# A change to a kernel

A Trainium2 kernel in raw Bass. Each change is traced through the code before it is run; then its result is given, and at the end why.

## The inputs

From the reference program:

~~~python
kernel_name = 'mk_early_fusion_d1_tok_img1024_r4_94aa29'
~~~

The reference program's inputs, by name, type and shape:

~~~text
x: float32 [8, 3, 128, 128]
txt: float32 [8, 77, 256]
L0_tok_Wp: float32 [256, 768]
L0_tok_b: float32 [256]
L0_attn_q_w1: float32 [256, 256]
L0_attn_q_b1: float32 [256]
L0_attn_q_w2: float32 [256, 256]
L0_attn_q_b2: float32 [256]
L0_attn_k_w1: float32 [256, 256]
L0_attn_k_b1: float32 [256]
L0_attn_k_w2: float32 [256, 256]
L0_attn_k_b2: float32 [256]
L0_attn_v_w: float32 [256, 256]
L0_attn_v_b: float32 [256]
L0_attn_g_w: float32 [256, 256]
L0_attn_g_b: float32 [256]
L0_attn_p_w: float32 [256, 256]
L0_attn_p_b: float32 [256]
L0_ffn_Wg: float32 [256, 8]
L0_ffn_W1: float32 [8, 256, 352]
L0_ffn_W2: float32 [8, 256, 352]
L0_ffn_W3: float32 [8, 352, 256]
L0_ffn_Ws1: float32 [256, 704]
L0_ffn_Ws2: float32 [256, 704]
L0_ffn_Ws3: float32 [704, 256]
~~~

## The kernel

This version passes the check below. Parts that the changes do not touch are left out, as marked.

~~~python
from contextlib import ExitStack
import concourse.bass as bass
from concourse import mybir
F32 = mybir.dt.float32
F32R = mybir.dt.float32r
U32 = mybir.dt.uint32
ALU = mybir.AluOpType
ACT = mybir.ActivationFunctionType
AX_X = mybir.AxisListType.X
P = 128
B, CH, IMG = 8, 3, 128
PATCH = 16
NP = (IMG // PATCH) ** 2
NT = 77
N = NP + NT
T = B * N
C = 256
KC = C // P
PD = CH * PATCH * PATCH
KP = PD // P
HEADS, HD = 16, 16
SCALE = float(HD) ** -0.5
EPS = 1e-5
E = 8
H = 352
HS = 704
KH = -(-H // P)
# ... lines 28 to 33 stand in the diff
XS = 8
TF = -(-T // P)
LAST = T - (TF - 1) * P
SLOTS = (2 * T + E * (P - 1)) // P
ROW = C + 4
NOBODY = 4096.0
# ... lines 40 to 42 left out
def fused_layer(nc, x, txt, Wp, tok_b, q_w1, q_b1, q_w2, q_b2, k_w1, k_b1, k_w2, k_b2, v_w, v_b,
                g_w, g_b, p_w, p_b, Wg, W1, W2, W3, Ws1, Ws2, Ws3, pos, out):
    h_dram = nc.dram_tensor("h_dram", [T, C], F32, kind="Internal").ap()
    mix_dram = nc.dram_tensor("mix_dram", [B, HEADS * N * HD], F32, kind="Internal").ap()
    slot_dram = nc.dram_tensor("slot_dram", [SLOTS * P, ROW], F32, kind="Internal").ap()
    out2d = out.rearrange("b t c -> (b t) c")
    with ExitStack() as ctx:
        at = [-(-nc.sbuf_base // 32) * 32]
        def place(name, shape, dt=F32, where=None):
            size = 4
            for n in shape[1:]:
                size *= n
            size = -(-size // 32) * 32
            off = at[0] if where is None else where[0]
            t = nc.alloc_sbuf_tensor_at(name, shape, dt, offset=off)
            if where is None:
                at[0] += size
            else:
                where[0] += size
                assert where[0] <= where[1], (name, where)
            return t
        def sem(name):
            return ctx.enter_context(nc.semaphore(name))
        e0 = at[0]
        w12 = place("w12", [P, E, KC, 2 * H])
        w3 = place("w3", [P, E, KH, C])
        under = [e0, at[0]]
        xst = place("xst", [P, CH, PATCH * IMG // 2], where=under)
        xrs = place("xrs", [P, CH, PATCH * IMG // 2], where=under)
        wpn = place("wpn", [P, KC, PD], where=under)
# ... lines 73 to 85 stand in the diff
        ws12 = place("ws12", [P, KC, 2 * HS], where=over)
        x2T = place("x2T", [P, KC, T], where=over)
        sil = place("sil", [P, 2, SW], where=over)
        lg = place("lg", [P, TF, E], where=over)
        lg2 = place("lg2", [P, TF, E], where=over)
        eq = place("eq", [P, TF, E], where=over)
        oh1 = place("oh1", [P, TF, E], where=over)
        oh2 = place("oh2", [P, TF, E], where=over)
        both = place("both", [P, TF, E], where=over)
        assert over[0] >= a0 + E * KH * C * 4
        xn2 = place("xn2", [P, TF, ROW], where=over)
        m1 = place("m1", [P, TF], where=over)
        m2 = place("m2", [P, TF], where=over)
        mx1 = place("mx1", [P, TF], where=over)
        mx2 = place("mx2", [P, TF], where=over)
        dif = place("dif", [P, TF], where=over)
        ex = place("ex", [P, TF], where=over)
        exs = place("exs", [P, TF], where=over)
        cnt = place("cnt", [P, E], where=over)
        cmpt = place("cmpt", [P, E, TF], where=over)
        ntl = place("ntl", [P, E], where=over)
        cume = place("cume", [P, E, E], where=over)
        base = place("base", [P, E], where=over)
        upto = place("upto", [P, E], where=over)
        g0 = at[0]
# ... lines 111 to 123 stand in the diff
        xn = place("xn", [P, TA, C])
        hI = place("hI", [P, TI, C])
        tx = place("tx", [P, B, C])
        over = [n0, at[0]]
# ... lines 128 to 135 stand in the diff
        tokb = place("tokb", [P, C])
        hsT = place("hsT", [P, NCH, KS, SW], where=[hs0, at[0]])
        assert hs0 + KS * SW * 4 <= w0
        over = [hs0, at[0]]
        sl_xTh = place("sl_xTh", [P, 2, C], F32R, where=over)
        sl_xTl = place("sl_xTl", [P, 2, C], F32R, where=over)
        assert over[0] <= hs0 + KS * SW * 4
        sl_s = place("sl_s", [P, 2, H], where=over)
        sl_h = place("sl_h", [P, 2, H], where=over)
        sl_hTh = place("sl_hTh", [P, 2, KH * P], F32R, where=over)
        sl_hTl = place("sl_hTl", [P, 2, KH * P], F32R, where=over)
        sl_y = place("sl_y", [P, 2, C], where=over)
        sl_x = place("sl_x", [P, 2, C])
        xsT = place("xsT", [P, 2, C])
        ident = place("ident", [P, P])
        ones = place("ones", [P, P])
        before = place("before", [P, P])
# ... lines 153 to 156 left out
        cb = place("cb", [P, 3, KC])
# ... lines 158 to 182 left out
        assert at[0] <= nc.sbuf_usable_end, at[0]
        ps = ctx.enter_context(nc.psum_tensor("ps", [P, 8, 512], F32))
        ld_wp, ld_x, ld_tx, ld_wn = sem("ld_wp"), sem("ld_x"), sem("ld_tx"), sem("ld_wn")
        ld_b, ld_ws, ld_we = sem("ld_b"), sem("ld_ws"), sem("ld_we")
        ld_xs = [sem(f"ld_xs{i}") for i in range(TF)]
        ld_hb = sem("ld_hb")
        ld_tail = sem("ld_tail")
        h_out, slot_zero = sem("h_out"), sem("slot_zero")
        mix_out = [sem(f"mix_out{b}") for b in range(B)]
        slot_out, out_init = sem("slot_out"), sem("out_init")
        sl_ld = [sem(f"sl_ld{i}") for i in range(2)]
        sl_add = sem("sl_add")
        k_set, k_ready, k_empty, w3_z = sem("k_set"), sem("k_ready"), sem("k_empty"), sem("w3_z")
# ... lines 196 to 204 stand in the diff
        hb_r, xs_t, xs_c, y_p, h2_r, st2, mv2, sd2, rs2_r, n2, n2_t, n2_c, r_l, lg_r, lg_z = (
            sem(n) for n in ("hb_r", "xs_t", "xs_c", "y_p", "h2_r", "st2", "mv2", "sd2", "rs2_r", "n2",
                             "n2_t", "n2_c", "r_l", "lg_r", "lg_z"))
        rt, rt_both, rt_pre, rt_dif, rt_ex, rt_done, rt_row = (
            sem(n) for n in ("rt", "rt_both", "rt_pre", "rt_dif", "rt_ex", "rt_done", "rt_row"))
        we_h, we_l = sem("we_h"), sem("we_l")
        s_up, s_sil, s_h, s_dn, s_o = (sem(n) for n in ("s_up", "s_sil", "s_h", "s_dn", "s_o"))
        sl_tx, sl_xh, sl_xl, sl_a, sl_b, sl_si, sl_hr, sl_th, sl_hh, sl_hl, sl_yp, sl_yr, sl_d, sl_g = (
            sem(n) for n in ("sl_tx", "sl_xh", "sl_xl", "sl_a", "sl_b", "sl_si", "sl_hr", "sl_th", "sl_hh", "sl_hl",
                             "sl_yp", "sl_yr", "sl_d", "sl_g"))
        block = ctx.enter_context(nc.Block())
        def cols(u):
            if u < TI:
                return P, slice(u * P, (u + 1) * P)
            return NT, slice(B * NP + (u - TI) * NT, B * NP + (u - TI + 1) * NT)
        def tile_of(gp, j):
            return gp if j == 0 else TI + 2 * gp + j - 1
        def last_batch(i):
            return (i * P + rows_of(i) - 1) // N
        def by_row(t, c):
            return t[:, c, :].rearrange("p (r w k) -> p w r k", w=8, k=PATCH)
        def by_patch(t, c):
# ... lines 227 to 232 stand in the diff
        GROUPS = [(2 * k, 2 * k + 1) for k in range(TF // 2)] + [(TF - 1,)]
        TURN2 = (5, 6)
        RANKS = P
        SPLIT0 = len(UPS) - E
        EARLY = 2 * (TI - 1)
# ... lines 238 to 243 stand in the diff
            n = rows_of(i)
            for b in range((i * P) // N, last_batch(i) + 1):
                q.wait_ge(mix_out[b], 32)
            if i >= XS:
                q.wait_ge(xs_t, i - XS + 1)
            q.dma_start(xs[0:n, i % XS, :], mix_rows[i * P:i * P + n, :]).then_inc(ld_xs[i], 16)
        def load_x(q, hf):
            for b in range(B):
# ... lines 252 to 254 left out
        def _(sp_):
            load_x(sp_, 0)
            sp_.dma_start(tx[0:NT, :, :], txt.rearrange("b t c -> t b c")).then_inc(ld_tx, 16)
            for n, w in enumerate((q_w1, k_w1, v_w, g_w, q_w2, k_w2, p_w)):
                sp_.dma_start(wnat[:, n, :, :], w.rearrange("(k p) c -> p k c", p=P)).then_inc(ld_wn, 16)
            sp_.dma_start(wg[:, :, :], Wg.rearrange("(k p) e -> p k e", p=P)).then_inc(ld_wn, 16)
            hv = h_dram.rearrange("(b t) c -> b t c", t=N)
            sp_.dma_start(hv[:, NP:N, :].rearrange("b t c -> b (t c)"), txt.rearrange("b t c -> b (t c)")).then_inc(h_out, 16)
            for i in range(TI):
                sp_.wait_ge(hi_r, i + 1)
                for j in range(2):
                    sp_.dma_start(hv[2 * i + j, 0:NP, :], hI[j * NP:(j + 1) * NP, i, :]).then_inc(h_out, 16)
            sp_.wait_ge(xn_t, 6)
            sp_.wait_ge(h_out, 16 * (1 + B))
            full = HS // P
            sp_.dma_start(ws3[:, 0:full, :], Ws3[0:full * P, :].rearrange("(k p) c -> p k c", p=P)).then_inc(ld_ws, 16)
            sp_.dma_start(ws3[0:HS - full * P, full, :], Ws3[full * P:HS, :]).then_inc(ld_ws, 16)
            sp_.wait_ge(xn_t, 6)
            sp_.dma_start(hb[:, 0:TF - 1, :], h_dram[0:(TF - 1) * P, :].rearrange("(i p) c -> p i c", p=P)).then_inc(ld_hb, 16)
# ... lines 274 to 285 stand in the diff
                v = mix_dram[b].rearrange("(h d n) -> d h n", h=HEADS, n=HD)
                r = (b % 2) * NP
                if b == B - 2:
# ... lines 289 to 294 stand in the diff
                while b % 2 and loaded < TF and last_batch(loaded) <= b:
                    load_rows(sp_, loaded, mix_rows)
                    loaded += 1
            for i in range(TF):
                sp_.wait_ge(s_o, i + 1)
                sp_.dma_start(out2d[i * P:i * P + rows_of(i), :], hb[0:rows_of(i), i, :]).then_inc(out_init, 16)
                if i == 4:
                    sp_.wait_ge(slot_out, 2 * TF * 16)
                    for s in range(2):
                        sp_.dma_start(sl_x[:, s, :], slot_dram[s * P:(s + 1) * P, 0:C]).then_inc(sl_ld[s], 16)
                    sp_.dma_start(tail[:, :, :], slot_dram[:, C:ROW].rearrange("(s p) c -> p s c", p=P)).then_inc(ld_tail, 16)
            def slot_load(s, j):
                sp_.wait_ge(sl_tx, s - 1)
                sp_.dma_start(sl_x[:, j, :], slot_dram[bass.ds(s * P, P), 0:C]).then_inc(sl_ld[j], 16)
            with sp_.Fori(1, SLOTS // 2) as i:
# ... lines 310 to 312 left out
            sp_.wait_ge(out_init, TF * 16)
            sp_.wait_ge(sl_add, SLOTS * 16)
        @block.gpsimd
        def _(pool):
            pool.memset(ident[:, :], 0.0).then_inc(k_set, 1)
# ... lines 318 to 325 left out
            pool.affine_select(out=ident[:, :], in_=ident[:, :], compare_op=ALU.not_equal, fill=1.0, base=0,
# ... lines 327 to 330 left out
                               pattern=[[1, P]], channel_multiplier=-1).then_inc(k_ready, 1)
            pool.affine_select(out=e_lt[:, :, :], in_=e_lt[:, :, :], compare_op=ALU.is_gt, fill=0.0, base=0,
                               pattern=[[1, E], [-1, E]], channel_multiplier=0).then_inc(k_ready, 1)
            bl = blocks[:, :, :].rearrange("p k (b n) -> p (k b) n", n=HD)
            pool.affine_select(out=bl, in_=bl, compare_op=ALU.is_ge, fill=0.0, base=0,
                               pattern=[[0, KC], [-HD, P // HD], [0, HD]], channel_multiplier=1).then_inc(k_set, 1)
# ... lines 337 to 342 stand in the diff
            pool.iota(tile_at[:, :], pattern=[[P, TF]], base=0, channel_multiplier=0, **io).then_inc(k_ready, 1)
            pool.iota(slot_no[:, :], pattern=[[1, SLOTS]], base=0, channel_multiplier=0, **io).then_inc(k_ready, 1)
            pool.iota(tok_no[:, :], pattern=[[P, TF]], base=0, channel_multiplier=1, **io).then_inc(k_ready, 1)
            row = lambda a: a.partition_broadcast(P)
            for j in range(2):
                pool.dma_start(posb[j * NP:(j + 1) * NP, :], pos).then_inc(ld_b, 16)
            pool.dma_start(tokb[:, :], row(tok_b)).then_inc(ld_b, 16)
            for n, w in enumerate((q_b1, k_b1, v_b)):
                pool.dma_start(cb[:, n, :], w.rearrange("(k p) -> p k", p=P), allow_slow_non_contiguous=True).then_inc(ld_b, 16)
            pool.dma_start(gb[:, :], row(g_b)).then_inc(ld_b, 16)
# ... lines 353 to 364 stand in the diff
            pool.wait_ge(ld_b, 16 * BIASES)
# ... lines 366 to 371 stand in the diff
                n = rows_of(i)
                for j in range(2):
                    pool.indirect_dma_start(
                        out=slot_dram, out_offset=bass.IndirectOffsetOnAxis(ap=posu[0:n, j, i:i + 1], axis=0),
                        in_=xn2[0:n, i, :], in_offset=None).then_inc(slot_out, 16)
            pool.wait_ge(out_init, TF * 16)
            pool.wait_ge(sl_g, 2)
            for s in range(SLOTS):
# ... lines 380 to 382 left out
                pool.indirect_dma_start(
                    out=out2d, out_offset=bass.IndirectOffsetOnAxis(ap=idx[:, s:s + 1], axis=0),
                    in_=sl_y[:, s % 2, :], in_offset=None, bounds_check=T - 1, oob_is_err=False,
# ... lines 386 to 388 left out
        def _(act):
            act.dma_start(wpn[:, :, :], Wp.rearrange("(k p) d -> p k d", p=P)).then_inc(ld_wp, 16)
            load_x(act, 1)
            for f in range(3):
                act.wait_ge(wp_t, f + 1)
                act.activation(wpT[:, 2 * f:2 * f + 2, :], ps[:, f, :].rearrange("p (a c) -> p a c", a=2), ACT.Copy).then_inc(wp_c, 1)
            act.wait_ge(ld_x, 32 * B)
            act.activation(by_patch(xrs, 1), by_row(xst, 1), ACT.Copy).then_inc(xr_a, 1)
            act.wait_ge(k_ready, CONSTS)
            act.wait_ge(mv_r, B)
# ... lines 399 to 412 stand in the diff
                r, _c = cols(tile_of(v // 3, v % 3))
                act.wait_ge(sp_y, v + 1)
                if v >= 3:
                    act.wait_ge(sp_q, v - 2)
                act.activation(spa[0:r, v % 3, :], spy[0:r, v % 3, :], ACT.Abs).then_inc(sp_a, 1)
                act.wait_ge(sp_a, v + 1)
                act.activation(spa[0:r, v % 3, :], spa[0:r, v % 3, :], ACT.Exp, scale=-1.0).then_inc(sp_e, 1)
                act.wait_ge(sp_e, v + 1)
                act.activation(spa[0:r, v % 3, :], spa[0:r, v % 3, :], ACT.Ln, bias=1.0).then_inc(sp_l, 1)
            def mix_copy(k):
# ... lines 423 to 425 left out
                n = len(GROUPS[k])
                act.activation(xsT[:, 0:n, :], ps[:, 6, 0:n * C].rearrange("p (a c) -> p a c", c=C), ACT.Copy).then_inc(xs_c, 1)
            for n, (c, w, m) in enumerate(P1):
                if n == 0:
                    act.wait_ge(ld_b, 16 * BIASES)
                if n == len(P1) // NCH:
# ... lines 432 to 439 stand in the diff
            for u in range(TA):
                act.wait_ge(pg_b, u + 1)
                r, _c = cols(u)
                act.activation(g[0:r, u, :], g[0:r, u, :], ACT.Gelu).then_inc(pg_c, 1)
            act.preload_act_table_set("natural_log_exp_and_others")
            for gp in range(TI):
                more = gp + 1 < TI
# ... lines 447 to 453 left out
            def deviations(i0, i1):
                act.wait_ge(mv2, i1)
                act.activation(rs[:, i0:i1], mv[:, i0:i1, 1], ACT.Sqrt, bias=eps[:, 0:1]).then_inc(sd2, 1)
            def x2_copy(i):
                n = rows_of(i)
                act.wait_ge(n2_t, i + 1)
                act.activation(x2T[:, :, i * P:i * P + n], ps[:, TURN2[i % 2], 0:C].rearrange("p (k c) -> p k c", k=KC)[:, :, 0:n],
                               ACT.Copy).then_inc(n2_c, 1)
# ... lines 462 to 468 left out
            def high12(e):
                act.activation(w12h[:, e, :, :], w12[:, e, :, :], ACT.Copy).then_inc(we_h, 1)
            def high3(e):
                act.activation(w3h[:, e, :, :], w3[:, e, :, :], ACT.Copy).then_inc(we_h, 1)
# ... lines 473 to 477 left out
            mix_copy(TI - 1)
            silu_up(2)
            mix_copy(TI)
# ... lines 481 to 488 left out
            act.wait_ge(ld_we, 16 * 4 * E)
            act.wait_ge(at_g, 2 * B)
            act.wait_ge(mix_out[B - 2], 32)
            act.wait_ge(mix_out[B - 1], 32)
# ... lines 493 to 498 left out
            act.wait_ge(w3_z, 1)
            for e in range(E):
                high3(e)
            def x_high(s, j):
                act.wait_ge(sl_tx, s + 1)
                act.activation(sl_xTh[:, j, :].rearrange("p (k c) -> p k c", k=KC), ps[:, 4 * j:4 * j + 2, 384:512],
                               ACT.Copy).then_inc(sl_xh, 1)
            def silu(s, j):
                act.wait_ge(sl_a, s + 1)
                act.activation(sl_s[:, j, :], ps[:, 4 * j, 0:H], ACT.Silu).then_inc(sl_si, 1)
            def h_high(s, j):
                act.wait_ge(sl_th, s + 1)
                act.activation(sl_hTh[:, j, :], ps[:, 4 * j + 2, 0:KH * P], ACT.Copy).then_inc(sl_hh, 1)
            def gated(s, j, first=False):
                act.wait_ge(sl_yp, s + 1)
                if not first:
                    act.wait_ge(sl_add, 16 * (s - 1))
                act.activation(sl_y[:, j, :], ps[:, 4 * j + 3, 0:C], ACT.Copy, scale=gate[:, bass.ds(s, 1)]).then_inc(sl_yr, 1)
# ... lines 517 to 521 left out
            def act_body(s, j, first=False):
# ... lines 523 to 525 left out
                gated(s, j, first)
# ... lines 527 to 539 left out
        def _(dve):
            dve.wait_ge(ld_x, 32 * B)
            for c in (0, 2):
                dve.tensor_copy(by_patch(xrs, c), by_row(xst, c)).then_inc(xr_d, 1)
            dve.memset(mv[:, :, :], 0.0).then_inc(st_r, 1)
            dve.wait_ge(st_r, 1)
            dve.wait_ge(ld_tx, 16)
            for b in range(B):
                dve.bn_stats(st[0:NT, TI + b, :], tx[0:NT, b, :]).then_inc(st_r, 1)
            for b in range(B):
                dve.wait_ge(st_r, b + 2)
                dve.bn_aggr(mv[0:NT, TI + b, :], st[0:NT, TI + b, :]).then_inc(mv_r, 1)
            for f in range(KP):
                dve.wait_ge(x_t, f + 1)
                c, w0 = f // 2, (f % 2) * 4
                dve.tensor_copy(patchT[:, 2 * c:2 * c + 2, :].rearrange("p h (q w) -> p h q w", w=8)[:, :, :, w0:w0 + 4],
                                ps[:, 4 + f % 4, :].rearrange("p (w h q) -> p h q w", w=4, h=2)).then_inc(x_c, 1)
            dve.wait_ge(ld_b, 16 * BIASES)
            dve.tensor_tensor(posb[:, :], posb[:, :], tokb[:, :], ALU.add).then_inc(posb_r, 1)
            dve.wait_ge(posb_r, 1)
            dve.wait_ge(sd_r, 1)
            dve.reciprocal(rs2[:, TI:TA], rs[:, TI:TA]).then_inc(rs_r, 1)
            dve.wait_ge(rs_r, 1)
# ... lines 563 to 568 stand in the diff
                dve.wait_ge(hi_r, i + 1)
# ... lines 570 to 581 stand in the diff
                if v >= 3:
                    dve.wait_ge(sp_q, v - 2)
                dve.tensor_tensor(spy[0:r, v % 3, :], ps[0:r, 4 + v % 2, :], qkb[0:r, :], ALU.add).then_inc(sp_y, 1)
            def soft_out(v):
                r, _c = cols(tile_of(v // 3, v % 3))
                dve.wait_ge(sp_l, v + 1)
# ... lines 588 to 613 left out
            def gate_mix(b):
                j, r = b % 2, (b % 2) * NP
                dve.wait_ge(at_o, b + 1)
                if b == 0:
                    dve.wait_ge(pg_c, TA)
                if b >= 2:
                    dve.wait_ge(mix_out[b - 2], 32)
                dve.tensor_tensor(ogi[r:r + NP, j, :], ps[r:r + NP, 2 + j, 0:C], g[r:r + NP, b // 2, :], ALU.mult).then_inc(at_g, 1)
                dve.tensor_tensor(ogt[0:NT, j, :], ps[0:NT, 2 + j, C:2 * C], g[0:NT, TI + b, :], ALU.mult).then_inc(at_g, 1)
            def stream(k):
                dve.wait_ge(y_p, k + 1)
                for a, i in enumerate(GROUPS[k]):
# ... lines 626 to 636 left out
            def normed(k, i0, i1):
# ... lines 638 to 640 left out
                for i in range(i0, i1):
                    n = rows_of(i)
                    dve.tensor_scalar(xn2[0:n, i, 0:C], hb[0:n, i, :], mv[0:n, i, 0:1], rs2[0:n, i:i + 1],
                                      ALU.subtract, ALU.mult).then_inc(n2, 1)
            for v in range(3):
                soft_in(v)
            for u in range(TA):
                r, _c = cols(u)
                dve.wait_ge(pg, u + 1)
                dve.tensor_tensor(g[0:r, u, :], ps[0:r, u % 4, 0:C], gb[0:r, :], ALU.add).then_inc(pg_b, 1)
                if u % 2 and u // 2 < 3:
                    soft_out(u // 2)
            for gp in range(TI):
                more = gp + 1 < TI
# ... lines 655 to 674 left out
            dve.wait_ge(at_o, B)
# ... lines 676 to 684 left out
            def low12(e):
                dve.wait_ge(we_h, e + 1)
                dve.tensor_tensor(w12l[:, e, :, :], w12[:, e, :, :], w12h[:, e, :, :], ALU.subtract).then_inc(we_l, 1)
            def low3(e):
                dve.wait_ge(we_h, E + e + 1)
                dve.tensor_tensor(w3l[:, e, :, :], w3[:, e, :, :], w3h[:, e, :, :], ALU.subtract).then_inc(we_l, 1)
            shared_h(0)
            shared_h(1)
            stream(TI - 1)
            shared_h(2)
            stream(TI)
# ... lines 696 to 701 left out
            full = (TF - 1) * E
            dve.tensor_copy(lg[:, 0:TF - 1, :], ps[:, 4, 0:full].rearrange("p (t e) -> p t e", e=E)).then_inc(lg_r, 1)
            dve.tensor_copy(lg[0:LAST, TF - 1, :], ps[0:LAST, 4, full:full + E]).then_inc(lg_r, 1)
# ... lines 705 to 727 left out
            dve.tensor_tensor(dif[:, :], m2[:, :], m1[:, :], ALU.subtract).then_inc(rt_dif, 1)
# ... lines 729 to 765 left out
            def x_low(s, j):
                dve.wait_ge(sl_xh, s + 1)
                dve.tensor_tensor(sl_xTl[:, j, :].rearrange("p (k c) -> p k c", k=KC), ps[:, 4 * j:4 * j + 2, 384:512],
                                  sl_xTh[:, j, :].rearrange("p (k c) -> p k c", k=KC), ALU.subtract).then_inc(sl_xl, 1)
# ... lines 770 to 773 left out
            dve.tensor_tensor(dg[:, :], tail[:, :, 1], tail[:, :, 2], ALU.subtract).then_inc(sl_d, 1)
# ... lines 775 to 779 left out
            def h_low(s, j):
                dve.wait_ge(sl_hh, s + 1)
                dve.tensor_tensor(sl_hTl[:, j, :], ps[:, 4 * j + 2, 0:KH * P], sl_hTh[:, j, :], ALU.subtract).then_inc(sl_hl, 1)
            def h_prod(s, j):
                dve.wait_ge(sl_si, s + 1)
                dve.wait_ge(sl_b, s + 1)
                dve.tensor_tensor(sl_h[:, j, :], sl_s[:, j, :], ps[:, 4 * j + 1, 0:H], ALU.mult).then_inc(sl_hr, 1)
# ... lines 787 to 799 left out
        def _(pe):
            pe.wait_ge(k_ready, CONSTS)
            pe.wait_ge(ld_wp, 16)
            for f in range(3):
                for kt in (2 * f, 2 * f + 1):
                    c0 = (kt % 2) * (PD // 2) + kt // 2
                    for k in range(KC):
                        ins = pe.transpose(ps[:, f, (kt % 2) * C + k * P:(kt % 2) * C + (k + 1) * P],
                                           wpn[:, k, c0:c0 + 3 * (P - 1) + 1:3], ident[:, :])
                ins.then_inc(wp_t, 1)
            pe.wait_ge(xr_d, 2)
            pe.wait_ge(xr_a, 1)
            for f in range(KP):
                if f >= 4:
                    pe.wait_ge(x_c, f - 3)
                for w in range(4):
# ... lines 816 to 821 stand in the diff
                for kt in range(KP):
# ... lines 823 to 843 stand in the diff
                                           xn[0:r, u0 + j, k * P:(k + 1) * P], ident[0:r, 0:r])
                ins.then_inc(xn_t, 1)
# ... lines 846 to 873 stand in the diff
                pe.wait_ge(sp_q, 3 * (b // 2) + 3)
                if b >= 2:
                    pe.wait_ge(at_m3, b - 1)
                for m in range(KC):
                    qc, kc = slice(m * P, (m + 1) * P), slice(C + m * P, C + (m + 1) * P)
                    pe.matmul(ps[:, b % 2, qc], qk[r:r + NP, s, 0, kc], qk[r:r + NP, s, 0, qc], start=True, stop=False)
                    ins = pe.matmul(ps[:, b % 2, qc], qk[0:NT, s, 1 + b % 2, kc], qk[0:NT, s, 1 + b % 2, qc],
# ... lines 881 to 888 left out
            def spread(b):
                pe.wait_ge(at_r, b // 2 + 1)
                for m in range(KC):
                    ins = pe.matmul(ps[:, b % 2, C + m * P:C + (m + 1) * P], zr[:, b % 2, m:m + 1].broadcast_to([P, P]),
                                    ident[:, :], start=True, stop=True)
                ins.then_inc(at_zb, 1)
            def mixed(b):
                r = (b % 2) * NP
# ... lines 897 to 899 left out
                for m in range(KC):
                    cs = slice(m * P, (m + 1) * P)
                    pe.matmul(ps[r:r + NP, 2 + b % 2, cs], vT[:, m, b * NP:(b + 1) * NP], mm3[:, b % 2, cs], start=True, stop=True)
                for m in range(KC):
                    cs = slice(m * P, (m + 1) * P)
                    ins = pe.matmul(ps[0:NT, 2 + b % 2, C + m * P:C + (m + 1) * P], vT[:, m, cols(TI + b)[1]],
                                    mm3[:, b % 2, cs], start=True, stop=True)
                ins.then_inc(at_o, 1)
            def project(k):
                for a, i in enumerate(GROUPS[k]):
# ... lines 910 to 913 left out
                    for c in range(KC):
                        ins = pe.transpose(ps[:, 6, a * C + c * P:a * C + c * P + n], xs[0:n, i % XS, c * P:(c + 1) * P], ident[0:n, 0:n])
                    if n < P:
                        for c in range(KC):
                            ins = pe.transpose(ps[:, 6, c * P + n:(c + 1) * P], xs[0:P - n, i % XS, c * P:(c + 1) * P],
                                               ident[0:P - n, 0:P - n])
                ins.then_inc(xs_t, 1)
                pe.wait_ge(xs_c, k + 1)
                if k >= 1:
                    pe.wait_ge(h2_r, GROUPS[k][0])
# ... lines 924 to 930 stand in the diff
                n = rows_of(i)
                pe.wait_ge(n2, i + 1)
                if i >= 2:
                    pe.wait_ge(n2_c, i - 1)
                for c in range(KC):
                    ins = pe.transpose(ps[:, TURN2[i % 2], c * P:c * P + n], xn2[0:n, i, c * P:(c + 1) * P], ident[0:n, 0:n])
                ins.then_inc(n2_t, 1)
            def route(i):
                n = rows_of(i)
                pe.wait_ge(n2_c, i + 1)
                for c in range(KC):
                    ins = pe.matmul(ps[0:n, 4, i * E:(i + 1) * E], x2T[:, c, i * P:i * P + n], wg[:, c, :],
# ... lines 943 to 957 stand in the diff
                v = 3 * gp + 3
                gram(2 * gp)
                gram(2 * gp + 1)
                if more:
                    layer2(v)
# ... lines 963 to 973 left out
            def shared_up(v):
                m, c = UPS[v]
                r = P if m < KS - 1 else HS - m * P
                cs = chunk(c)
                if v >= 2:
                    pe.wait_ge(s_h, v - 1)
                for n in range(2):
                    for k in range(KC):
                        ins = pe.matmul(ps[0:r, PAIR[v % 2] + n, 0:rows_in(cs)], ws12[:, k, n * HS + m * P:n * HS + m * P + r],
                                        x2T[:, k, cs], start=(k == 0), stop=(k == KC - 1))
                ins.then_inc(s_up, 1)
            pe.wait_ge(sp_y, 3 * TI)
            pe.wait_ge(xs_c, TI - 1)
# ... lines 987 to 992 left out
            pe.wait_ge(at_m3, B)
            pe.wait_ge(at_g, 2 * B)
            shared_up(0)
            shared_up(1)
            project(TI - 1)
            shared_up(2)
            project(TI)
# ... lines 1000 to 1008 left out
            full = (TF - 1) * E
            flat = both[:, :, :].rearrange("p t e -> p (t e)")
            pe.matmul(ps[:, 4, RANKS:RANKS + full], before[:, :], flat[:, 0:full], start=True, stop=False, skip_group_check=True)
            pe.matmul(ps[:, 4, RANKS + full:RANKS + full + E], before[0:LAST, :], flat[0:LAST, full:full + E], start=False, stop=False, skip_group_check=True)
# ... lines 1013 to 1021 left out
            for i in range(TF):
                n = rows_of(i)
                c, c0 = i * P // SW, i * P % SW
# ... lines 1025 to 1028 left out
                for k in range(KS):
                    r = P if k < KS - 1 else HS - k * P
                    ins = pe.matmul(ps[0:n, DOWN[i % 4], 0:C], hsT[0:r, c, k, c0:c0 + n], ws3[0:r, k, :],
                                    start=(k == 0), stop=(k == KS - 1))
                ins.then_inc(s_dn, 1)
            def x_turn(s, j, i):
                pe.wait_ge(sl_ld[j], 16 * (i + 1))
                for k in range(KC):
                    ins = pe.transpose(ps[:, 4 * j + k, 384:512], sl_x[:, j, k * P:(k + 1) * P], ident[:, :])
                ins.then_inc(sl_tx, 1)
            def up(s, j, e):
                pe.wait_ge(sl_xl, s + 1)
                for n, done in ((0, sl_a), (1, sl_b)):
                    for k in range(KC):
                        at12 = bass.ds(e * (KC * 2 * H) + k * 2 * H + n * H, H)
                        for x, w in ((sl_xTh, w12hf), (sl_xTh, w12lf), (sl_xTl, w12hf)):
                            ins = pe.matmul(ps[:, 4 * j + n, 0:H], x[:, j, k * P:(k + 1) * P], w[:, at12],
                                            start=(k == 0 and w is w12hf and x is sl_xTh), stop=(k == KC - 1 and x is sl_xTl))
                    ins.then_inc(done, 1)
            def h_turn(s, j):
                pe.wait_ge(sl_hr, s + 1)
                for k in range(KH):
                    c0 = min(k * P, H - P)
                    ins = pe.transpose(ps[:, 4 * j + 2, k * P:(k + 1) * P], sl_h[:, j, c0:c0 + P], ident[:, :])
                ins.then_inc(sl_th, 1)
            def down(s, j, e, first=False):
                pe.wait_ge(sl_hl, s + 1)
                if not first:
                    pe.wait_ge(sl_yr, s - 1)
                for k in range(KH):
                    at3 = bass.ds(e * (KH * C) + k * C, C)
                    for h, w in ((sl_hTh, w3hf), (sl_hTh, w3lf), (sl_hTl, w3hf)):
                        ins = pe.matmul(ps[:, 4 * j + 3, 0:C], h[:, j, k * P:(k + 1) * P], w[:, at3],
                                        start=(k == 0 and w is w3hf and h is sl_hTh), stop=(k == KH - 1 and h is sl_hTl))
# ... lines 1063 to 1073 left out
            def pe_body(s, j, i, first=False, turn=True, more=True):
# ... lines 1075 to 1080 left out
                down(s, j, expert(s), first)
# ... lines 1082 to 1102 left out
def kernel(**inputs):
# ... lines 1104 to 1113 left out
    args.append(nc.dram_tensor("out_0_dram", (B, N, C), _mybir.dt.float32, kind="ExternalOutput").ap())
# ... lines 1115 to 1117 left out
~~~

## The check

Each version is built for the chip and then run in the instruction-level simulator with its race detector on. The run must end, and the outputs must be finite and agree with the reference within bounds. A version can fail by a data race, a semaphore race, a deadlock, NaN or inf, wrong values, a read of memory that it has not written, or a refusal by the build. The simulator fills memory that was never written with NaN and refuses most reads of bytes that still belong to an earlier tile. The race detector takes semaphore waits and drains, with what follows from them, as order. Queue order serves between TensorE's matmuls and transposes, except in the row-tile case below; on another engine it does not order a compute instruction's write after an earlier compute instruction's read, whatever the distance. It also counts as data races, when nothing orders them, two engines on one PSUM bank and 32-partition quadrant, reads included; two matmuls from different row tiles of one tiling mode into one bank and quadrant; and two Pool instructions in which different Q7 cores both read or both write the same 16 partitions, the cores being counted from each operand's start partition. A wait on an engine's compute instruction covers its earlier compute instructions. Most reads of SBUF or PSUM bytes last written under another tensor's name are refused, padding included.

## Change 1, to the kernel above

~~~diff
--- before.py
+++ after.py
@@ -28,6 +28,7 @@
 KS = -(-HS // P)
 NCH = 3
 CW = T // NCH
+XT = KC * T + P - NT + 1
 SW = 384
 TI = B // 2
 TA = TI + B
@@ -73,13 +74,19 @@
         wpT = place("wpT", [P, KP, C], where=under)
         patchT = place("patchT", [P, KP, B * NP], where=under)
         wnat = place("wnat", [P, 7, KC, C], where=under)
-        QW1, KW1, VW, GW, QW2, KW2, PW = range(7)
+        QW1, KW1, VW, GW, QW2, KW2 = range(6)
         w12l = nc.alloc_sbuf_tensor_at("w12l", [P, E, KC, 2 * H], F32R, offset=e0)
         w3l = nc.alloc_sbuf_tensor_at("w3l", [P, E, KH, C], F32R, offset=e0 + E * KC * 2 * H * 4)
+        w30 = e0 + E * KC * 2 * H * 4
+        over = [w30, at[0]]
+        xTl = place("xTl", [P, XT], F32R, where=over)
+        k1Tl = place("k1Tl", [P, XT], F32R, where=over)
+        over[0] = max(over[0], under[0])
+        wTl2 = place("wTl2", [P, 2, KC, C], F32R, where=over)
         a0 = at[0]
-        xT = place("xT", [P, KC, T])
-        q1T = place("q1T", [P, KC, T])
-        k1T = place("k1T", [P, KC, T])
+        xTh = place("xTh", [P, XT], F32R)
+        q1Th = place("q1Th", [P, XT], F32R)
+        k1Th = place("k1Th", [P, XT], F32R)
         vT = place("vT", [P, KC, T])
         over = [a0, at[0]]
         w3h = nc.alloc_sbuf_tensor_at("w3h", [P, E, KH, C], F32R, offset=a0)
@@ -111,13 +118,17 @@
         g = place("g", [P, TA, C])
         qk = place("qk", [P, 2, 3, 2 * C])
         spy = place("spy", [P, 3, 2 * C])
+        q1s = place("q1s", [P, 4, CW], where=[at[0], at[0] + 3 * 2 * C * 4])
         spa = place("spa", [P, 3, 2 * C])
+        l0 = at[0]
+        wTl1 = nc.alloc_sbuf_tensor_at("wTl1", [P, 4, KC, C], F32R, offset=l0)
         mm2 = place("mm2", [P, 2, C])
         zs = place("zs", [P, 2, KC])
         zr = place("zr", [P, 2, KC])
         mm3 = place("mm3", [P, 2, C])
         ogi = place("ogi", [P, 2, C])
         ogt = place("ogt", [P, 2, C])
+        assert l0 + 4 * KC * C * 4 <= at[0]
         over = [g0, at[0]]
         w12h = place("w12h", [P, E, KC, 2 * H], F32R, where=over)
         n0 = at[0]
@@ -128,8 +139,12 @@
         ws3 = place("ws3", [P, KS, C], where=over)
         hb = place("hb", [P, TF, C], where=over)
         hs0 = over[0]
+        at[0] += 32
+        q1Tl = nc.alloc_sbuf_tensor_at("q1Tl", [P, XT], F32R, offset=hs0)
+        assert hs0 + XT * 4 <= at[0]
         w0 = at[0]
-        wT = place("wT", [P, 7, KC, C])
+        wTh = place("wTh", [P, 6, KC, C], F32R)
+        pwT = place("pwT", [P, KC, C])
         xs = place("xs", [P, XS, C], where=[w0, w0 + 4 * KC * C * 4])
         qkb = place("qkb", [P, 2 * C])
         posb = place("posb", [P, C])
@@ -196,9 +211,10 @@
         wp_t, wp_c, x_t, x_c = sem("wp_t"), sem("wp_c"), sem("x_t"), sem("x_c")
         xr_a, xr_d = sem("xr_a"), sem("xr_d")
         posb_r, emb, hi_r = sem("posb_r"), sem("emb"), sem("hi_r")
-        w_t, w_c = sem("w_t"), sem("w_c")
-        st_r, mv_r, sd_r, rs_r, xn_r, xn_t, xn_c = (sem(n) for n in ("st_r", "mv_r", "sd_r", "rs_r", "xn_r", "xn_t", "xn_c"))
-        p1, p1_c, pg, pg_b, pg_c = (sem(n) for n in ("p1", "p1_c", "pg", "pg_b", "pg_c"))
+        w_t, w_c, w_l = sem("w_t"), sem("w_c"), sem("w_l")
+        st_r, mv_r, sd_r, rs_r, xn_r, xn_t, xn_c, xn_l, pads = (
+            sem(n) for n in ("st_r", "mv_r", "sd_r", "rs_r", "xn_r", "xn_t", "xn_c", "xn_l", "pads"))
+        p1, p1_c, p1_h, p1_l, pg, pg_b, pg_c = (sem(n) for n in ("p1", "p1_c", "p1_h", "p1_l", "pg", "pg_b", "pg_c"))
         sp, sp_y, sp_a, sp_e, sp_l, sp_q = (sem(n) for n in ("sp", "sp_y", "sp_a", "sp_e", "sp_l", "sp_q"))
         at_a, at_m, at_m2, at_z, at_zs, at_r, at_zb, at_m3, at_o, at_g = (
             sem(n) for n in ("at_a", "at_m", "at_m2", "at_z", "at_zs", "at_r", "at_zb", "at_m3", "at_o", "at_g"))
@@ -227,6 +243,7 @@
             return t[:, c, :].rearrange("p (w r k) -> p w r k", w=8, k=PATCH)
         CONSTS = 12
         P1 = [(c, w, m) for c in range(NCH - 1, -1, -1) for w in range(3) for m in range(KC)]
+        SPLITS = [n for n, (_c, w, _m) in enumerate(P1) if w < 2]
         BIASES = 10
         PAIR = (0, 2)
         UPS = [(m, c) for c in range(NCH) for m in range(KS)]
@@ -238,6 +255,14 @@
         DOWN = (4, 5, 6, 7)
         def chunk(c):
             return slice(c * SW, min((c + 1) * SW, T))
+        def wl(w):
+            return wTl1[:, w, :, :] if w < QW2 else wTl2[:, w - QW2, :, :]
+        def turned(f):
+            w = 2 * NT if f < 4 else 2 * P
+            c0 = B * NP + f * w if f < 4 else (f - 4) * w
+            return c0, w
+        def parts(x):
+            return x[:, 0:KC * T].rearrange("p (k t) -> p k t", k=KC)
         def rows_in(s):
             return s.stop - s.start
         def load_rows(q, i, mix_rows):
@@ -274,12 +299,9 @@
             sp_.dma_start(hb[0:LAST, TF - 1, :], h_dram[(TF - 1) * P:T, :]).then_inc(ld_hb, 16)
             sp_.wait_ge(emb, TI)
             sp_.wait_ge(w_t, 7)
-            full = H // P
             for e in range(E):
                 sp_.dma_start(w12[:, e, :, 0:H], W1[e].rearrange("(k p) h -> p k h", p=P)).then_inc(ld_we, 16)
                 sp_.dma_start(w12[:, e, :, H:2 * H], W2[e].rearrange("(k p) h -> p k h", p=P)).then_inc(ld_we, 16)
-                sp_.dma_start(w3[:, e, 0:full, :], W3[e, 0:full * P, :].rearrange("(k p) c -> p k c", p=P)).then_inc(ld_we, 16)
-                sp_.dma_start(w3[KH * P - H:P, e, full, :], W3[e, full * P:H, :]).then_inc(ld_we, 16)
             mix_rows = mix_dram.rearrange("b (t c) -> (b t) c", c=C)
             loaded = 0
             for b in range(B):
@@ -289,6 +311,10 @@
                     sp_.wait_ge(sp, 3 * TI)
                     for n, w in enumerate((Ws1, Ws2)):
                         sp_.dma_start(ws12[:, :, n * HS:(n + 1) * HS], w.rearrange("(k p) h -> p k h", p=P)).then_inc(ld_ws, 16)
+                    full = H // P
+                    for e in range(E):
+                        sp_.dma_start(w3[:, e, 0:full, :], W3[e, 0:full * P, :].rearrange("(k p) c -> p k c", p=P)).then_inc(ld_we, 16)
+                        sp_.dma_start(w3[KH * P - H:P, e, full, :], W3[e, full * P:H, :]).then_inc(ld_we, 16)
                 sp_.wait_ge(at_g, 2 * b + 2)
                 sp_.dma_start(v[0:NP], ogi[r:r + NP, b % 2, :].rearrange("p (h n) -> p h n", n=HD)).then_inc(mix_out[b], 16)
                 sp_.dma_start(v[NP:N], ogt[0:NT, b % 2, :].rearrange("p (h n) -> p h n", n=HD)).then_inc(mix_out[b], 16)
@@ -337,6 +363,8 @@
             pool.wait_ge(k_set, 7)
             pool.affine_select(out=bl, in_=bl, compare_op=ALU.is_ge, fill=0.0, base=HD - 1,
                                pattern=[[0, KC], [HD, P // HD], [0, HD]], channel_multiplier=-1).then_inc(k_ready, 1)
+            for x in (xTh, q1Th, k1Th):
+                pool.memset(x[:, KC * T:XT].bitcast(F32), 0.0).then_inc(pads, 1)
             io = dict(allow_small_or_imprecise_dtypes=True)
             pool.iota(e_up[:, :], pattern=[[1, E]], base=0, channel_multiplier=0, **io).then_inc(k_ready, 1)
             pool.iota(e_dn[:, :], pattern=[[-1, E]], base=E, channel_multiplier=0, **io).then_inc(k_ready, 1)
@@ -353,12 +381,9 @@
             pool.dma_start(qkb[:, 0:C], row(q_b2)).then_inc(ld_b, 16)
             pool.dma_start(qkb[:, C:2 * C], row(k_b2)).then_inc(ld_b, 16)
             pool.dma_start(pb[:, :], row(p_b)).then_inc(ld_b, 16)
-            pool.wait_ge(emb, TI)
-            pool.wait_ge(w_t, 7)
-            pool.memset(w3[0:KH * P - H, :, KH - 1, :], 0.0).then_inc(w3_z, 1)
             pool.memset(empty[:, C:C + 1], NOBODY).then_inc(k_empty, 1)
             pool.wait_ge(k_empty, 1)
-            pool.wait_ge(ld_we, 16 * 4 * E)
+            pool.wait_ge(ld_we, 16 * 2 * E)
             pool.dma_start(slot_dram.rearrange("(s p) c -> p s c", p=P),
                            empty[:, :].unsqueeze(1).broadcast_to([P, SLOTS, ROW])).then_inc(slot_zero, 16)
             pool.wait_ge(ld_hb, 32)
@@ -366,6 +391,8 @@
             for i in range(TF):
                 n = rows_of(i)
                 pool.tensor_tensor(hb[0:n, i, :], hb[0:n, i, :], pb[0:n, :], ALU.add).then_inc(hb_r, 1)
+            pool.wait_ge(sp, 3 * TI)
+            pool.memset(w3[0:KH * P - H, :, KH - 1, :], 0.0).then_inc(w3_z, 1)
             pool.wait_ge(slot_zero, 16)
             pool.wait_ge(rt_done, 1)
             for i in range(TF):
@@ -399,14 +426,15 @@
             act.activation(rs[:, TI:TA], mv[:, TI:TA, 1], ACT.Sqrt, bias=eps[:, 0:1]).then_inc(sd_r, 1)
             for f in range(7):
                 act.wait_ge(w_t, f + 1)
-                act.activation(wT[:, f, :, :], ps[:, 4 + f % 4, :].rearrange("p (a c) -> p a c", a=2), ACT.Copy).then_inc(w_c, 1)
+                act.activation(wTh[:, f, :, :] if f < 6 else pwT[:, :, :],
+                               ps[:, 4 + (f + 2) % 4, :].rearrange("p (a c) -> p a c", a=2), ACT.Copy).then_inc(w_c, 1)
             act.wait_ge(mv_r, TA)
             act.activation(rs[:, 0:TI], mv[:, 0:TI, 1], ACT.Sqrt, bias=eps[:, 0:1]).then_inc(sd_r, 1)
             def xn_copy(f):
                 act.wait_ge(xn_t, f + 1)
-                w = 2 * NT if f < 4 else 2 * P
-                c0 = B * NP + f * w if f < 4 else (f - 4) * w
-                act.activation(xT[:, :, c0:c0 + w], ps[:, f % 4, :].rearrange("p (k c) -> p k c", k=KC)[:, :, 0:w], ACT.Copy).then_inc(xn_c, 1)
+                c0, w = turned(f)
+                act.activation(parts(xTh)[:, :, c0:c0 + w], ps[:, f % 4, :].rearrange("p (k c) -> p k c", k=KC)[:, :, 0:w],
+                               ACT.Copy).then_inc(xn_c, 1)
             for f in range(4):
                 xn_copy(f)
             def soft(v):
@@ -432,8 +460,14 @@
                     xn_copy(4)
                     xn_copy(5)
                 act.wait_ge(p1, n + 1)
-                act.activation((q1T, k1T, vT)[w][:, m, c * CW:(c + 1) * CW], ps[:, 4 + n % 4, 0:CW], ACT.Gelu,
-                               bias=cb[:, w, m:m + 1]).then_inc(p1_c, 1)
+                if w < 2:
+                    i = SPLITS.index(n)
+                    if i >= 4:
+                        act.wait_ge(p1_l, i - 3)
+                    y = q1s[:, i % 4, :]
+                else:
+                    y = vT[:, m, c * CW:(c + 1) * CW]
+                act.activation(y, ps[:, 4 + n % 4, 0:CW], ACT.Gelu, bias=cb[:, w, m:m + 1]).then_inc(p1_c, 1)
             act.preload_act_table_set("natural_log_exp_and_others")
             for v in range(3):
                 soft(v)
@@ -563,6 +597,24 @@
             for u in range(TI, TA):
                 dve.tensor_scalar(xn[0:NT, u, :], tx[0:NT, u - TI, :], mv[0:NT, u, 0:1], rs2[0:NT, u:u + 1],
                                   ALU.subtract, ALU.mult).then_inc(xn_r, 1)
+            def weight_low(f):
+                dve.wait_ge(w_c, f + 1)
+                dve.tensor_tensor(wl(f), ps[:, 4 + (f + 2) % 4, :].rearrange("p (a c) -> p a c", a=2), wTh[:, f, :, :],
+                                  ALU.subtract).then_inc(w_l, 1)
+            def xn_low(f):
+                c0, w = turned(f)
+                dve.wait_ge(xn_c, f + 1)
+                dve.tensor_tensor(parts(xTl)[:, :, c0:c0 + w], ps[:, f % 4, :].rearrange("p (k c) -> p k c", k=KC)[:, :, 0:w],
+                                  parts(xTh)[:, :, c0:c0 + w], ALU.subtract).then_inc(xn_l, 1)
+            def split(i):
+                c, w, m = P1[SPLITS[i]]
+                cs = slice(m * T + c * CW, m * T + (c + 1) * CW)
+                dve.wait_ge(p1_c, SPLITS[i] + 1)
+                dve.tensor_copy((q1Th, k1Th)[w][:, cs], q1s[:, i % 4, :]).then_inc(p1_h, 1)
+                dve.wait_ge(p1_h, i + 1)
+                dve.tensor_tensor((q1Tl, k1Tl)[w][:, cs], q1s[:, i % 4, :], (q1Th, k1Th)[w][:, cs], ALU.subtract).then_inc(p1_l, 1)
+            for f in range(4):
+                weight_low(f)
             for i in range(TI):
                 dve.wait_ge(emb, i + 1)
                 dve.tensor_tensor(hI[:, i, :], ps[:, i, 0:C], posb[:, :], ALU.add).then_inc(hi_r, 1)
@@ -570,12 +622,26 @@
                 dve.bn_stats(st[:, i, :], hI[:, i, :]).then_inc(st_r, 1)
                 dve.wait_ge(st_r, 2 + B + i)
                 dve.bn_aggr(mv[:, i, :], st[:, i, :]).then_inc(mv_r, 1)
+            weight_low(QW2)
+            weight_low(KW2)
+            for x in (xTl, k1Tl, q1Tl):
+                dve.memset(x[:, KC * T:XT].bitcast(F32), 0.0).then_inc(pads, 1)
+            for f in range(4):
+                xn_low(f)
             dve.wait_ge(sd_r, 2)
             dve.reciprocal(rs2[:, 0:TI], rs[:, 0:TI]).then_inc(rs_r, 1)
             dve.wait_ge(rs_r, 2)
             for u in range(TI):
                 dve.tensor_scalar(xn[:, u, :], hI[:, u, :], mv[:, u, 0:1], rs2[:, u:u + 1],
                                   ALU.subtract, ALU.mult).then_inc(xn_r, 1)
+            dve.wait_ge(h_out, 16 * (1 + B))
+            first = len(SPLITS) // NCH
+            for i in range(first):
+                split(i)
+            xn_low(4)
+            xn_low(5)
+            for i in range(first, len(SPLITS)):
+                split(i)
             def soft_in(v):
                 r, _c = cols(tile_of(v // 3, v % 3))
                 dve.wait_ge(sp, v + 1)
@@ -816,6 +882,20 @@
                     c0 = ((f % 2) * 4 + w) * P
                     ins = pe.transpose(ps[:, 4 + f % 4, w * P:(w + 1) * P], xrs[:, f // 2, c0:c0 + P], ident[:, :])
                 ins.then_inc(x_t, 1)
+            def weight_turn(f):
+                if f < 4:
+                    pe.wait_ge(x_c, 3 + f)
+                else:
+                    pe.wait_ge(w_c, f - 3)
+                    pe.wait_ge(w_l, f - 3)
+                for k in range(KC):
+                    for m in range(KC):
+                        ins = pe.transpose(ps[:, 4 + (f + 2) % 4, k * C + m * P:k * C + (m + 1) * P],
+                                           wnat[:, f, m, k * P:(k + 1) * P], ident[:, :])
+                ins.then_inc(w_t, 1)
+            pe.wait_ge(ld_wn, 16 * 8)
+            for f in range(4):
+                weight_turn(f)
             pe.wait_ge(x_c, KP)
             pe.wait_ge(wp_c, 3)
             for i in range(TI):
@@ -823,21 +903,14 @@
                     ins = pe.matmul(ps[:, i, 0:C], patchT[:, kt, i * P:(i + 1) * P], wpT[:, kt, :],
                                     start=(kt == 0), stop=(kt == KP - 1))
                 ins.then_inc(emb, 1)
-            pe.wait_ge(ld_wn, 16 * 8)
-            for f in range(7):
-                if f >= 4:
-                    pe.wait_ge(w_c, f - 3)
-                for k in range(KC):
-                    for m in range(KC):
-                        ins = pe.transpose(ps[:, 4 + f % 4, k * C + m * P:k * C + (m + 1) * P],
-                                           wnat[:, f, m, k * P:(k + 1) * P], ident[:, :])
-                ins.then_inc(w_t, 1)
+            for f in range(4, 7):
+                weight_turn(f)
             pe.wait_ge(hi_r, TI)
             def xn_turn(f):
                 r, u0, s = (NT, TI + 2 * f, 2 * f + 2) if f < 4 else (P, 2 * (f - 4), B + 2 * (f - 4) + 2)
                 pe.wait_ge(xn_r, s)
                 if f >= 4:
-                    pe.wait_ge(xn_c, f - 3)
+                    pe.wait_ge(xn_l, f - 3)
                 for k in range(KC):
                     for j in range(2):
                         ins = pe.transpose(ps[:, f % 4, k * C + j * r:k * C + (j + 1) * r],
@@ -846,28 +919,36 @@
             for f in range(4):
                 xn_turn(f)
             pe.wait_ge(w_c, 7)
+            pe.wait_ge(w_l, 6)
+            pe.wait_ge(pads, 6)
             for n, (c, w, m) in enumerate(P1):
                 if n == 0:
-                    pe.wait_ge(xn_c, 4)
+                    pe.wait_ge(xn_l, 4)
                 if n == len(P1) // NCH:
                     xn_turn(4)
                     xn_turn(5)
-                    pe.wait_ge(xn_c, 6)
+                    pe.wait_ge(xn_l, 6)
                 if n >= 4:
                     pe.wait_ge(p1_c, n - 3)
                 for k in range(KC):
-                    ins = pe.matmul(ps[:, 4 + n % 4, 0:CW], wT[:, w, k, m * P:(m + 1) * P],
-                                    xT[:, k, c * CW:(c + 1) * CW], start=(k == 0), stop=(k == KC - 1))
+                    ms, cs = slice(m * P, (m + 1) * P), slice(k * T + c * CW, k * T + (c + 1) * CW)
+                    passes = ((wTh[:, w, k, ms], xTh[:, cs]), (wTh[:, w, k, ms], xTl[:, cs]), (wl(w)[:, k, ms], xTh[:, cs]))
+                    for a, (lhs, rhs) in enumerate(passes):
+                        ins = pe.matmul(ps[:, 4 + n % 4, 0:CW], lhs, rhs, start=(k + a == 0), stop=(k == KC - 1 and a == 2))
                 ins.then_inc(p1, 1)
+            def token_major(out, src, cs, w):
+                for k in range(KC):
+                    c128 = slice(k * T + cs.start, k * T + cs.start + P)
+                    passes = ((src[0], wTh[:, w, k, :]), (src[0], wl(w)[:, k, :]), (src[1], wTh[:, w, k, :]))
+                    for a, (lhs, rhs) in enumerate(passes):
+                        ins = pe.matmul(out, lhs[:, c128], rhs, start=(k + a == 0), stop=(k == KC - 1 and a == 2))
+                return ins
             def layer2(v):
-                u = tile_of(v // 3, v % 3)
-                r, cs = cols(u)
+                cs = cols(tile_of(v // 3, v % 3))[1]
                 if v >= 2:
                     pe.wait_ge(sp_y, v - 1)
-                for n, (src, w) in enumerate(((q1T, QW2), (k1T, KW2))):
-                    for k in range(KC):
-                        ins = pe.matmul(ps[0:r, 4 + v % 2, n * C:(n + 1) * C], src[:, k, cs], wT[:, w, k, :],
-                                        start=(k == 0), stop=(k == KC - 1))
+                for n, (src, w) in enumerate((((q1Th, q1Tl), QW2), ((k1Th, k1Tl), KW2))):
+                    ins = token_major(ps[:, 4 + v % 2, n * C:(n + 1) * C], src, cs, w)
                 ins.then_inc(sp, 1)
             def gram(b):
                 s, r = (b // 2) % 2, (b % 2) * NP
@@ -924,7 +1005,7 @@
                 for a, i in enumerate(GROUPS[k]):
                     n = rows_of(i)
                     for c in range(KC):
-                        ins = pe.matmul(ps[0:n, 7, a * C:(a + 1) * C], xsT[:, a, c * P:c * P + n], wT[:, PW, c, :],
+                        ins = pe.matmul(ps[0:n, 7, a * C:(a + 1) * C], xsT[:, a, c * P:c * P + n], pwT[:, c, :],
                                         start=(c == 0), stop=(c == KC - 1))
                 ins.then_inc(y_p, 1)
             def turn2(i):
@@ -943,15 +1024,13 @@
                                     start=(c == 0), stop=(c == KC - 1))
                 ins.then_inc(r_l, 1)
             pe.wait_ge(p1_c, len(P1))
+            pe.wait_ge(p1_l, len(SPLITS))
             for v in range(3):
                 layer2(v)
             for u in range(TA):
-                r, cs = cols(u)
                 if u >= 4:
                     pe.wait_ge(pg_b, u - 3)
-                for k in range(KC):
-                    ins = pe.matmul(ps[0:r, u % 4, 0:C], xT[:, k, cs], wT[:, GW, k, :], start=(k == 0), stop=(k == KC - 1))
-                ins.then_inc(pg, 1)
+                token_major(ps[:, u % 4, 0:C], (xTh, xTl), cols(u)[1], GW).then_inc(pg, 1)
             pe.wait_ge(pg_b, TA)
             for gp in range(TI):
                 more = gp + 1 < TI
~~~

### Trace

1. Hunks in order.
 - XT = 2·1128+128−77+1 = 2308.
 - SBUF placement: xTl, k1Tl, wTl2 are laid from w30 over the old under area. xTh, q1Th, k1Th replace xT, q1T, k1T.
 - q1s goes under spa, wTl1 under mm2 to ogt, q1Tl at hs0, and wT splits into wTh and pwT.
 - Semaphores w_l, xn_l, pads, p1_h, p1_l; helpers SPLITS, wl, turned, parts.
 - SP: the w3 loads move to b == B−2, still on ld_we.
 - Pool: pad memsets for three high tensors; the first ld_we wait becomes 16·2·E; the w3 memset moves behind sp.
 - ACT: wTh/pwT copies from banks 4+(f+2)%4, xTh copies, Gelu into q1s or vT.
 - DVE: weight_low, xn_low, split, and pad memsets for xTl, k1Tl, q1Tl.
 - PE: weight turns 0 to 3 before emb and 4 to 6 after it, three-pass matmuls, 128-row outputs.

2. Weight turn banks. f = 0..6 use banks 6, 7, 4, 5, 6, 7, 4. Turn 0 waits x_c 3, which frees bank 6 (x transpose 2). Turn 3 waits x_c 6, which frees bank 5. Turns 4, 5, 6 wait w_c and w_l at 1, 2, 3, so both readers of the reused bank are done. DVE reads a bank only after `dve.wait_ge(w_c, f + 1)`, so ACT and DVE do not meet there. Is there a cycle? ACT copies 0 to 3 need turns 0 to 3, which need only x_c; DVE then does weight_low(0..3) and the hI loop, and PE's emb waits on neither. No cycle.

3. Addresses in the expert area, in bytes from e0. w12 takes 8·2·704·4 = 45056, so w30 = 45056, and w3 ends at 69632. The under chain: xst 0–12288, xrs to 24576, wpn to 30720, wpT to 36864, patchT to 49152, wnat to 63488 (7·2·256·4 = 14336). xTl has 2308·4 = 9232 bytes, rounded to 9248: 45056–54304. k1Tl: 54304–63552. wTl2 starts at max(63552, 63488) = 63552 and ends at 67648, inside the limit and clear of wnat. Early writes by weight_low(4) and (5) therefore hurt nothing in wnat.

4. Pads of the low tensors. DVE runs `weight_low(QW2)`, `weight_low(KW2)`, then `dve.memset(x[:, KC * T:XT].bitcast(F32), 0.0)` for xTl, k1Tl, q1Tl. The pad starts 2256·4 = 9024 bytes into each tensor.
 - xTl pad: 54080–54288. In wnat this is element (54080−49152)/4 = 1232, weight 2. Weight turn 2 is finished, since w_c 6 follows from w_t 6. It closes.
 - k1Tl pad: 63328–63536. In wnat this is element 14176/4 = 3544 up to its end at 3584. Weight 6 holds 3072–3583, so the pad overlays wnat[:, 6, 1, 216:256], 160 bytes on all partitions.

5. Is the read of weight 6 done before that memset? The reader is PE's weight_turn(6), m = 1, k = 1: `wnat[:, f, m, k * P:(k + 1) * P]`, columns 128–255. It increments w_t to 7. DVE's strongest wait so far is in weight_low(5): w_c ≥ 6. ACT's sixth copy waited for w_t ≥ 6, which covers turns 0 to 5 only. The hI loop's emb, hi_r and st_r waits concern work before turn 4 or DVE itself. Conversely, turn 6 waits only w_c 3 and w_l 3 and nothing on pads. So the PE read and the DVE write are unordered. PE may well finish first in time, but no semaphore says so. The Trainium architecture page says engines run in parallel and synchronize only through semaphores, which leaves this pair a data race on SBUF.

6. Could a later wait rescue it? `pe.wait_ge(pads, 6)` comes after the transposes and orders only PE's later reads behind the memset. The finding stays.

7. q1Tl pad: hs0 is n0 + 6144 + 9216 = n0 + 15360, so the pad is n0 + 24384–24592, over the end of tx (16384–24576). DVE read tx earlier for xn. The later waits on its own hi_r and st_r cover those earlier DVE instructions. The SP copies of hI are covered by `dve.wait_ge(h_out, 16 * (1 + B))` before the splits.

8. The ld_we count. Sixteen w12 DMAs give 256 = `16 * 2 * E`, the Pool wait. The w3 DMAs add to the same semaphore and are issued after `sp_.wait_ge(sp, 3 * TI)`, a PE count; the printed SP lines do not wait for the w12 DMAs or for Pool passing its wait. Unless a left-out line orders them, early w3 increments could fill the 256 while w12 is unfinished. The DMA page warns that a shared semaphore with two DMAs in flight proves nothing below the full total. This is a suspected semaphore race too, but it sits much later in the run than step 5.

9. Remaining places. xn_turn(4) waits xn_l 1, so bank 0 is read by both engines first. Splits: q1s slot i%4 is refilled only after p1_l ≥ i−3, and P1 bank reuse by p1_c covers ACT's reads. Layer2 takes 128 columns: the last text tile of k = 1 starts at 1128+1051 = 2179 and ends at 2307, inside 2308 and zeroed there. The w3 memset waits sp 12; the gate matmuls precede layer2(3), so xTl and wTl2 are no longer read. w3h's assert: 11264+9024+3072+1728 = 25088 ≥ 24576.

10. Operand legality. The low and high F32R tiles are written by copies and subtracts from fp32, as the expert split writes its own. The bitcast pads are the one new form; whether the builder objects to it, the Trainium skill does not say.

11. Weighing. The k1Tl pad memset against PE's transpose of weight 6 is unordered on every schedule and comes early. The ld_we wait comes second. The forecast is a data race, reported at the overlap of k1Tl's pad with the tail of wnat.

Verdict before the run: it fails with a data race (chance of passing: 4 in 100).

### Result

The version failed with a data race.

~~~text
RaceCondition: Single-core race (core 0)
WRITE(k1Tl_60) without proper synchronization with prior op READ(wnat_56) which is PE instruction #88, but this WRITE is only synchronized with PE instructions through #84.
Prior Instruction I-1763 :  PE Matmult out=[dt.float32@ps_set+2432:[[4096, 128], [1, 128]]] in=[dt.float32@ident_125_set:[[128, 128], [1, 128]], dt.float32@wnat_56_set+3456:[[3584, 128], [1, 128]]] start_tensor_calc=True stop_tensor_calc=True is_transpose=True tile_size=(128, 128) tile_position=(0, 0)  update:S[w_t]++1
Current Instruction I-1085 : DVE Memset out=[dt.float32@k1Tl_60_set+2256:[[2308, 128], [1, 52]]] mode=Const constant=0  update:S[pads]++1
~~~

## Trying a fix

Step 5 found this: instruction #88 is weight_turn(6)'s last transpose, reading `wnat` at +3456, and DVE's k1Tl memset is ordered only through #84. DVE needs `w_t` at 7 before the pads. Step 8's suspected `ld_we` race would also need w12's 256 ordered before the w3 loads.

~~~diff
--- before.py
+++ after.py
@@ -312,4 +312,5 @@
                     for n, w in enumerate((Ws1, Ws2)):
                         sp_.dma_start(ws12[:, :, n * HS:(n + 1) * HS], w.rearrange("(k p) h -> p k h", p=P)).then_inc(ld_ws, 16)
+                    sp_.wait_ge(ld_we, 16 * 2 * E)
                     full = H // P
                     for e in range(E):
@@ -625,4 +626,5 @@
             weight_low(QW2)
             weight_low(KW2)
+            dve.wait_ge(w_t, 7)
             for x in (xTl, k1Tl, q1Tl):
                 dve.memset(x[:, KC * T:XT].bitcast(F32), 0.0).then_inc(pads, 1)
~~~

Turn 6 needs only w_c 3 and w_l 3, both supplied before the new DVE wait, so no cycle arises. SP waits for 256 that its own sixteen w12 loads supply, so every w3 increment follows those that Pool counts. Both counts are exact. What remains is the risk of a later fault that the early stop hid, in overlaid places, left-out lines or the values of the three-pass products. Chance of passing: 77 in 100.

The patched version passed the check.

The run confirms that the patched version passes; it was not run on a chip. The `w_t` wait cures the reported race. The `ld_we` wait was not tested alone, and the try guessed that no left-out line gives its order. It likely adds no order. Turn 6 does not need "only w_c 3 and w_l 3": PE also passes `pe.wait_ge(x_c, KP)` and `pe.wait_ge(wp_c, 3)` first, neither behind the pads.

## Why change 1 failed

The rule that decides the case is on the architecture page of the Trainium skill: engines synchronize only through semaphores. Before the change, the printed writes of SP and Pool to `w3`, which is laid over `wnat`, stood behind `wait_ge(w_t, 7)`; the pads gave DVE such a write without that wait. A chip has no guard either: a late transpose would take zeros into `pwT` (not run).

The trace in hindsight. The forecast was right, and steps 4 and 5 decided it. Step 2 slips in saying that turns 0 to 3 need only `x_c`: they also stand behind `pe.wait_ge(ld_wn, 16 * 8)`, whose DMAs SP issues ahead of the first wait in its printed lines, so the finding of no cycle stands. The byte sums of steps 3, 4, 7 and 9 come out the same when recounted.

Step 8's suspicion on `ld_we` is not settled by the runs. The first stopped at the data race, and the patched version has the added wait. An increment that a wait did not count is also safe when ordered after that wait. Pool raises `hb_r` after its `ld_we` wait, so left-out lines that wait on `hb_r` and lead to `sp` 12 could already give that order. Step 10's doubt about the bitcast memset is settled for the build and the check, since the patched version keeps it and passed.

To carry over. When a new tensor is laid over an old one, compute which bytes each early write touches, pads included, and check that the order before the write, from semaphore waits and drains and what follows from them, covers every earlier use of those bytes, up to the last one and not just to one count earlier.
